# A change to a kernel

A Trainium2 kernel in raw Bass. Each change is traced through the code before it is run; then its result is given, and at the end why.

## The inputs

From the reference program:

~~~python
kernel_name = 'mk_seq_postln_d4_jaxref_r8_1d4ce8'
~~~

The reference program's inputs, by name, type and shape:

~~~text
L0_attn_x: float32 [8, 256, 256]
L0_attn_norm_scale: float32 [256]
L0_attn_in_proj_w: float32 [256, 1284]
L0_attn_conv_weight: float32 [4, 512]
L0_attn_conv_bias: float32 [512]
L0_attn_A_log: float32 [4]
L0_attn_dt_bias: float32 [4]
L0_attn_D: float32 [512]
L0_attn_out_proj_w: float32 [512, 256]
L0_ffn_w_gate: int8 [256, 1024]
L0_ffn_w_up: int8 [256, 1024]
L0_ffn_w_down: int8 [1024, 256]
L0_ffn_s_gate: float32 [1024]
L0_ffn_s_up: float32 [1024]
L0_ffn_s_down: float32 [256]
L1_attn_w_qkv: float32 [256, 6144]
L1_attn_w_o: float32 [2048, 256]
L1_ffn_gate_w: float32 [32, 256]
L1_ffn_Wg: float32 [32, 256, 96]
L1_ffn_Wu: float32 [32, 256, 96]
L1_ffn_Wd: float32 [32, 96, 256]
L1_ffn_cWg: float32 [16, 256, 128]
L1_ffn_cWu: float32 [16, 256, 128]
L1_ffn_cWd: float32 [16, 128, 256]
L2_attn_in_proj_w: float32 [1024, 256]
L2_attn_conv_w: float32 [512, 4]
L2_attn_conv_b: float32 [512]
L2_attn_x_proj_w: float32 [160, 512]
L2_attn_dt_proj_w: float32 [512, 128]
L2_attn_dt_proj_b: float32 [512]
L2_attn_A_log: float32 [512, 16]
L2_attn_D: float32 [512]
L2_attn_out_proj_w: float32 [256, 512]
L2_ffn_w_gate_up: float32 [2048, 256]
L2_ffn_w_proj: float32 [256, 1024]
L3_attn_ln1_g: float32 [256]
L3_attn_ln1_b: float32 [256]
L3_attn_ln2_g: float32 [256]
L3_attn_ln2_b: float32 [256]
L3_attn_wq: float32 [256, 256]
L3_attn_bq: float32 [256]
L3_attn_wkv: float32 [256, 32]
L3_attn_bkv: float32 [32]
L3_attn_wo: float32 [256, 256]
L3_attn_bo: float32 [256]
L3_attn_wfc: float32 [256, 1024]
L3_attn_bfc: float32 [1024]
L3_attn_wproj: float32 [1024, 256]
L3_attn_bproj: float32 [256]
L3_ffn_W_router: float32 [256, 8]
L3_ffn_W_gate: float32 [256, 688]
L3_ffn_W_up: float32 [256, 688]
L3_ffn_W_down: float32 [688, 256]
L3_ffn_sA_gate: float32 [256, 8]
L3_ffn_sB_gate: float32 [8, 688]
L3_ffn_sA_up: float32 [256, 8]
L3_ffn_sB_up: float32 [8, 688]
L3_ffn_sA_down: float32 [688, 8]
L3_ffn_sB_down: float32 [8, 256]
L3_ffn_A_gate: float32 [8, 256, 8]
L3_ffn_B_gate: float32 [8, 8, 688]
L3_ffn_A_up: float32 [8, 256, 8]
L3_ffn_B_up: float32 [8, 8, 688]
L3_ffn_A_down: float32 [8, 688, 8]
L3_ffn_B_down: float32 [8, 8, 256]
L3_ffn_expert_bias: float32 [8]
~~~

## The kernel

This version passes the check below. Parts that the changes do not touch are left out, as marked.

~~~python
from contextlib import ExitStack
import concourse.bass as bass
from concourse import mybir
P = 128
F32 = mybir.dt.float32
F32R = mybir.dt.float32r
BF16 = mybir.dt.bfloat16
I32 = mybir.dt.int32
I8 = mybir.dt.int8
ALU = mybir.AluOpType
ACT = mybir.ActivationFunctionType
AX_X = mybir.AxisListType.X
ITEMS, SEQ, D = 8, 256, 256
NT = SEQ // P
KC = D // P
# ... lines 16 to 22 left out
        self.X, self.ident, self.half, self.eps = shared.X, shared.ident, shared.half, shared.eps
        self.xin = self.sb("xin", [P, NT, D])
        self.xT = [self.sb(f"xT{p}", [P, KC, SEQ]) for p in range(2)]
# ... lines 26 to 30 left out
        self.rstd = self.sb("rstd", [P, NT])
# ... lines 32 to 37 left out
    def semaphores(self, names):
        return [self.ctx.enter_context(self.nc.semaphore(f"{self.name}_{n}", num=self.free_sems.pop(0))) for n in names.split()]
    def sb(self, n, shape, dt=F32):
        return self.ctx.enter_context(self.nc.sbuf_tensor(f"{self.name}_{n}", shape, dt))
# ... lines 42 to 57 left out
def stage(ph, pool, i):
    pool.wait_ge(ph.x_turned, i)
    ph.nc.gpsimd.tensor_copy(ph.xin[:, :, :], ph.X[:, i]).then_inc(ph.x_staged, 1)
def turn(ph, pe, i, bank=None):
    bank = bank or ph.T
    pe.wait_ge(ph.x_staged, i + 1)
    pe.wait_ge(ph.xT_ready, i)
    for kc in range(KC):
        for j in range(NT):
            last = ph.nc.tensor.transpose(bank[:, kc * SEQ + j * P:kc * SEQ + (j + 1) * P],
                                          ph.xin[:, j, kc * P:(kc + 1) * P], ph.ident[:, :])
    last.then_inc(ph.x_turned, 1)
def keep(ph, act, i, p):
    act.wait_ge(ph.x_turned, i + 1)
    ph.nc.scalar.copy(ph.xT[p][:, :, :].rearrange("p k t -> p (k t)"), ph.T[:, :]).then_inc(ph.xT_ready, 1)
def keep_high(ph, act, i, high, bank=None):
# ... lines 74 to 76 left out
def keep_low(ph, dve, i, high, low, ready, bank=None):
# ... lines 78 to 81 left out
def add_and_stats(ph, dve, i, y, times=None):
# ... lines 83 to 85 left out
        ph.nc.vector.scalar_tensor_tensor(out=ph.r[:, :, :], in0=ph.X[:, i], scalar=times, in1=y,
                                          op0=ALU.mult, op1=ALU.add).then_inc(ph.y_added, 1)
# ... lines 88 to 96 left out
def rstd(ph, pool, i):
    pool.wait_ge(ph.var_ready, (i + 1) * NT)
    ph.nc.gpsimd.tensor_tensor(ph.vpe[:, :], ph.mv[:, :, 1], ph.eps[:, :], ALU.add).then_inc(ph.eps_added, 1)
    pool.wait_ge(ph.eps_added, i + 1)
    ph.nc.gpsimd.tensor_tensor(ph.rstd[:, :], ph.vpe[:, :], ph.half[:, :], ALU.pow).then_inc(ph.rstd_ready, 1)
def normalize(ph, dve, i):
    dve.wait_ge(ph.rstd_ready, i + 1)
    for j in range(NT):
        ph.nc.vector.tensor_scalar(ph.X[:, i, j], ph.r[:, j, :], ph.mv[:, j, 0:1], ph.rstd[:, j:j + 1],
                                   ALU.subtract, ALU.mult).then_inc(ph.x_done, 1)
def l0_attn(nc, sh, w):
    DI = w["L0_attn_out_proj_w"].shape[0]
    NH = w["L0_attn_A_log"].shape[0]
    NS = (w["L0_attn_in_proj_w"].shape[1] - 2 * DI - NH) // 2
    CONV = w["L0_attn_conv_weight"].shape[1]
    FC = DI // P
# ... lines 113 to 119 left out
        ph = Phase(nc, ctx, "l0a", sh)
# ... lines 121 to 129 left out
        wi = ph.sb("wi", [P, KC, 2 * DI + NH + 2 * NS])
        wo = ph.sb("wo", [P, FC, D])
        nsb = ph.sb("nsb", [P, D])
        Db = ph.sb("Db", [P, DI])
        cw = ph.sb("cw", [P, CONV, FC])
# ... lines 135 to 146 left out
        cv = ph.sb("cv", [P, FC, SEQ])
        xs = ph.sb("xs", [P, FC, SEQ])
# ... lines 149 to 163 left out
        yg = ph.sb("yg", [P, NT, DI])
        ygT = ph.sb("ygT", [P, NT, FC, P])
# ... lines 166 to 520 left out
    FC = FF // P
    with ExitStack() as ctx:
        ph = Phase(nc, ctx, "l0f", sh)
# ... lines 524 to 552 left out
            def item(i, p, first=False):
                stage(ph, pool, i + 1)
                if not first:
                    rstd(ph, pool, i - 1)
# ... lines 557 to 627 left out
            def residual(k):
                dve.wait_ge(ph.y_ready, k + 1)
                for j in range(NT):
                    nc.vector.tensor_tensor(ys[:, j, :], ph.Y[:, j * D:(j + 1) * D], sd[:, :], ALU.mult).then_inc(ph.x_done, 1)
                dve.wait_ge(ph.x_done, k * 2 * NT + NT)
                add_and_stats(ph, dve, k, ys[:, :, :])
# ... lines 634 to 665 left out
def product(pe, out, parts, first=True, last=True, **more):
    passes = [(a, b) for lh, ll, rh, rl in parts for a, b in ((lh, rh), (lh, rl), (ll, rh)) if a is not None and b is not None]
    for n, (a, b) in enumerate(passes):
        ins = pe.matmul(out, a, b, start=(first and n == 0), stop=(last and n == len(passes) - 1), **more)
    return ins
def l1_attn(nc, sh, w):
# ... lines 672 to 674 left out
    with ExitStack() as ctx:
        ph = Phase(nc, ctx, "l1a", sh)
# ... lines 677 to 688 left out
        wo = ph.sb("wo", [P, NH, D], F32R)
# ... lines 690 to 744 left out
            def item(i, p, steps, first=False):
                stage(ph, pool, i + 1)
                if not first:
                    rstd(ph, pool, i - 1)
# ... lines 749 to 856 left out
        def _(dve):
# ... lines 858 to 862 left out
            def residual(k, q):
                dve.wait_ge(ph.y_ready, k + 1)
                add_and_stats(ph, dve, k, YB[q][:, :].rearrange("p (j n) -> p j n", j=NT))
# ... lines 866 to 932 left out
def l1_ffn(nc, sh, w):
    E, _, EI = w["L1_ffn_Wg"].shape
    SE, _, SI = w["L1_ffn_cWg"].shape
    TOPK = 4
# ... lines 937 to 940 left out
    TT = ITEMS * NT
    ROOM = TT * P
    TILES = (TT * P * TOPK - E) // P + E
    XL, YO, YG = 6, 4, 4
    with ExitStack() as ctx:
        ph = Phase(nc, ctx, "l1f", sh)
# ... lines 947 to 977 left out
        back = ph.sb("back", [P, TT, TOPK], mybir.dt.uint32)
# ... lines 979 to 1005 left out
        yg = [flat[:, n * room:(n + 1) * room].rearrange("p (j k d) -> p j k d", j=NT, k=TOPK) for n in range(YG)]
# ... lines 1007 to 1017 left out
        def _(sp):
# ... lines 1019 to 1022 left out
            for dst, name, width in ((wL, "", EI), (wS, "c", SI)):
                for n, half in ((0, "Wg"), (1, "Wu")):
                    src = w["L1_ffn_" + name + half].rearrange("e (k p) i -> k p e i", p=P)
# ... lines 1026 to 1216 left out
        def _(dve):
# ... lines 1218 to 1220 left out
            for i in range(ITEMS):
                t0, t1 = i * NT, (i + 1) * NT
# ... lines 1223 to 1257 left out
            for n, (edge, what) in enumerate(((end_e, end_e), (end_e, n_e), (start_e, n_e))):
                ins = nc.vector.scalar_tensor_tensor(out=begun[:, n, :], in0=edge[:, :], scalar=tau[:, 0:1], in1=what[:, :],
# ... lines 1260 to 1305 left out
            nc.vector.tensor_scalar(back[:, :, :], top[:, :, 0:TOPK], -1.0, None, ALU.add).then_inc(back_ready, 1)
# ... lines 1307 to 1321 left out
            for i in range(ITEMS):
                dve.wait_ge(ph.x_done, i * NT)
                dve.wait_ge(gathered[i % YG], 16 * NT * TOPK * (i // YG + 1))
                for k in range(TOPK):
                    for j in range(NT):
# ... lines 1327 to 1329 left out
                        nc.vector.scalar_tensor_tensor(out=ph.r[:, j, :], in0=yg[i % YG][:, j, k, :], scalar=wk[:, t, k:k + 1],
                                                       in1=ph.r[:, j, :] if k else sh.X[:, i, j], op0=ALU.mult, op1=ALU.add
# ... lines 1332 to 1334 left out
                normalize(ph, dve, i)
def l2_attn(nc, sh, w):
    CONV, FC = w["L2_attn_conv_w"].shape[1:]
    DI = FC * P
    NS = w["L2_attn_A_log"].shape[1]
    R = w["L2_attn_dt_proj_w"].shape[0]
# ... lines 1341 to 1360 stand in the diff
        wo = ph.sb("wo", [P, FC, D])
        cw = ph.sb("cw", [P, CONV, FC])
        cb = ph.sb("cb", [P, FC])
# ... lines 1364 to 1372 stand in the diff
        diag = [ph.sb(f"diag{n}", [P, NT, NS, HP]) for n in range(2)]
# ... lines 1374 to 1393 stand in the diff
        def _(sp):
            for dst, name in ((cw[:, :, :], "L2_attn_conv_w"), (cb[:, :], "L2_attn_conv_b"), (db[:, :], "L2_attn_dt_proj_b"),
                              (Dc[:, :], "L2_attn_D")):
                sp.dma_start(dst, w[name]).then_inc(small_loaded, 16)
            sp.dma_start(An[:, :, :], w["L2_attn_A_log"].rearrange("(c p) n -> p c n", p=P)).then_inc(small_loaded, 16)
            sp.dma_start(wi[:, :, :], w["L2_attn_in_proj_w"].rearrange("(k p) n -> p k n", p=P)).then_inc(w_loaded, 16)
            sp.dma_start(wx[:, :, :], w["L2_attn_x_proj_w"].rearrange("(k p) n -> p k n", p=P)).then_inc(w_loaded, 16)
# ... lines 1401 to 1414 stand in the diff
                pool.wait_ge(dB_ready, (k - 1) * NU)
            nc.gpsimd.tensor_tensor(diag[q][:, j], id64[:, None, :].to_broadcast([P, NS, HP]),
# ... lines 1417 to 1435 stand in the diff
                    if u == 0:
# ... lines 1437 to 1494 stand in the diff
                for c in range(FC):
                    last = nc.tensor.transpose(F[j][:, c * P:(c + 1) * P], dx[:, c, j * P:(j + 1) * P], sh.ident[:, :])
                last.then_inc(dx_turned, 1)
        def pe_dB(pe, i, u, q, first=False):
            c, s0 = u // HU, u % HU * UN
            if u == 0:
                pe.wait_ge(dxT_kept, (i + 1) * NT)
                pe.wait_ge(diag_ready, (i + 1) * NT)
            if not first or u >= 2:
                pe.wait_ge(scanned, i * NU + u - 1)
            out = dB[u % 2][:, :].rearrange("p (n t) -> p n t", t=SEQ)
            for swap in range(2):
                if swap:
                    pe.wait_ge(half_dB, (i * NU + u + 1) * 2)
                for j in range(NT):
                    for a, m in ((0, 2 * swap), (HP, 2 - 2 * swap)):
                        last = nc.tensor.matmul(out[:, m:m + 2, j * P + a:j * P + a + HP], dxT[q][a:a + HP, j, c * P:(c + 1) * P],
                                                diag[q][a:a + HP, j, s0 + m:s0 + m + 2, :], start=True, stop=True)
# ... lines 1513 to 1519 stand in the diff
                if not first:
# ... lines 1521 to 1527 stand in the diff
                for j in range(NT):
# ... lines 1529 to 1657 stand in the diff
                    act.wait_ge(delta_ready, i + 1)
                if not first or u >= RING:
                    act.wait_ge(scanned, i * NU + u - RING + 1)
                for n in range(UN):
# ... lines 1662 to 1732 stand in the diff
            dve.wait_ge(a_exp, 1)
            nc.vector.tensor_scalar(An[:, :, :], An[:, :, :], -1.0, None, ALU.mult).then_inc(a_ready, 1)
            for pair in range(2):
# ... lines 1736 to 1741 stand in the diff
                for j in range(NT):
                    nc.vector.tensor_tensor(yg[:, j, :], YS[j][:, :], sz[q][:, j, :], ALU.mult).then_inc(yg_ready, 1)
# ... lines 1744 to 1750 stand in the diff
                    if not first or u >= RING:
# ... lines 1752 to 1774 stand in the diff
def l2_ffn(nc, sh, w):
    GROUP = 64
    FF = w["L2_ffn_w_proj"].shape[1]
    FC = FF // P
    RT = 2 * FC
    NR = RT + KC * FF // D
    NG = NR * D // GROUP
    with ExitStack() as ctx:
        ph = Phase(nc, ctx, "l2f", sh)
        (w_loaded, ones_ready, wb_ready, abs_ready, sum_ready, scale_ready, sign_ready, above_ready, signed_ready,
         hat_ready, diff_ready, q_ready, w_turned, w_kept, gu_ready, silu_ready, gu_used, sq_ready, ss_ready, ms_ready,
         inv_ready, xl_ready, ah_ready, al_ready, sq_added) = ph.semaphores(
            "w_loaded ones_ready wb_ready abs_ready sum_ready scale_ready sign_ready above_ready signed_ready hat_ready "
# ... lines 1788 to 1794 left out
        scale = ph.sb("scale", [P, NG], BF16)
# ... lines 1796 to 1811 left out
        WT = [GU[n][:, :].bitcast(BF16).rearrange("p (m t) -> p m t", t=P) for n in range(2)]
# ... lines 1813 to 1825 left out
        def _(pool):
            nc.gpsimd.memset(ones[:, :], 1.0).then_inc(ones_ready, 1)
            nc.gpsimd.tensor_copy(identb[:, :], ph.ident[:, :]).then_inc(ones_ready, 1)
# ... lines 1829 to 1915 left out
        def _(act):
# ... lines 1917 to 1920 left out
            for n in range(len(TURNS) // 8):
                act.wait_ge(w_turned, n + 1)
                src = WT[n % 2][:, :, :].rearrange("p m t -> p (m t)")
# ... lines 1924 to 1929 left out
            def item(i, p, first=False):
                for step in range(FC + 1):
                    if step < FC:
                        f = step
                        act.wait_ge(gu_ready, i * FC + f + 1)
                        if not first or f >= 2:
                            act.wait_ge(gu_used, i * FC + f - 1)
                        nc.scalar.activation(gs[:, f % 2, :], GU[f % NB][:, 0:SEQ], ACT.Silu).then_inc(silu_ready, 1)
                    if step >= 1:
                        f = step - 1
                        act.wait_ge(gu_used, i * FC + f + 1)
                        if f == 0 and not first:
                            act.wait_ge(ph.y_ready, i - 1)
                        nc.scalar.copy(ah[p][:, f, :], a[:, f, :]).then_inc(ah_ready, 1)
                    if step == 5:
                        keep_high(ph, act, i + 1, xh[1 - p])
# ... lines 1946 to 1951 left out
        def _(dve):
# ... lines 1953 to 1975 left out
            def residual(k):
                dve.wait_ge(inv_ready, k + 1)
                dve.wait_ge(ph.y_ready, k + 1)
                for j in range(NT):
                    nc.vector.scalar_tensor_tensor(out=ph.r[:, j, :], in0=ph.Y[:, j * D:(j + 1) * D], scalar=inv[:, j:j + 1],
                                                   in1=ph.X[:, k, j], op0=ALU.mult, op1=ALU.add).then_inc(ph.y_added, 1)
                dve.wait_ge(ph.y_added, (k + 1) * NT)
                mean_and_variance(ph, dve, k)
# ... lines 1984 to 2014 left out
def l3_attn(nc, sh, w):
# ... lines 2016 to 2019 left out
    FC = FF // P
    SCALE = float(HD) ** -0.5
    assert SCALE == 0.25
    ST = [(0, h, 4, P) for h in range(0, NH, 4)] + [(1, h, 2, 2 * P) for h in range(0, NH, 2)]
    NS = len(ST)
    with ExitStack() as ctx:
        ph = Phase(nc, ctx, "l3a", sh)
# ... lines 2027 to 2038 left out
        wo = ph.sb("wo", [P, KC, D])
# ... lines 2040 to 2126 left out
            def item(i, first=False):
                if not first:
                    second_norm(i - 1)
                rsqrt(pool, var1_ready, eps1_added, rstd1_ready, mv1, vp1, rs1, i + 1)
                pool.wait_ge(r1_ready, i * NT)
                nc.gpsimd.tensor_tensor(wait_carrier[:, :], ph.half[:, 0:1], ph.half[:, 0:1], ALU.add)
                for j in range(NT):
                    nc.gpsimd.tensor_tensor(xb[:, j, :], ph.X[:, i, j], bo[:, :], ALU.add).then_inc(xb_ready, 1)
                keys(pool, i + 1)
                if not first:
                    rstd(ph, pool, i - 1)
# ... lines 2138 to 2144 left out
        def qkv(pe, k, q):
            pe.wait_ge(ph.xT_ready, k + 1)
            xT = ph.xT[q]
# ... lines 2148 to 2351 left out
            def residual(k):
                dve.wait_ge(xrb_ready, (k + 1) * NT)
                dve.wait_ge(ph.y_ready, k + 1)
                dve.wait_ge(ph.x_done, k * NT)
                nc.vector.tensor_tensor(ph.r[:, :, :], xr[:, :, :], ph.Y[:, :].rearrange("p (j n) -> p j n", j=NT), ALU.add
                                        ).then_inc(ph.y_added, 1)
                dve.wait_ge(ph.y_added, k + 1)
                mean_and_variance(ph, dve, k)
# ... lines 2360 to 2417 left out
def l3_ffn(nc, sh, w):
    _, E, R = w["L3_ffn_A_gate"].shape
    FF = w["L3_ffn_W_gate"].shape[1]
    CH = [(f, min(P, FF - f * P)) for f in range((FF + P - 1) // P)]
    FC = len(CH)
    FULL = FF // P
    TAIL = FF - FULL * P
    TOPK = 2
# ... lines 2426 to 2429 left out
        ph = Phase(nc, ctx, "l3f", sh)
# ... lines 2431 to 2642 left out
def program(nc, w, out, phases=None):
    with ExitStack() as ctx:
        sh = Shared()
        sh.X = ctx.enter_context(nc.sbuf_tensor("X", [P, ITEMS + 1, NT, D], F32))
        sh.ident = ctx.enter_context(nc.sbuf_tensor("ident", [P, P], F32))
        sh.half = ctx.enter_context(nc.sbuf_tensor("minus_half", [P, NT], F32))
        sh.eps = ctx.enter_context(nc.sbuf_tensor("eps", [P, NT], F32))
# ... lines 2650 to 2703 left out
~~~

## The check

Each version is built for the chip and then run in the instruction-level simulator with its race detector on. The run must end, and the outputs must be finite and agree with the reference within bounds. A version can fail by a data race, a semaphore race, a deadlock, NaN or inf, wrong values, a read of memory that it has not written, or a refusal by the build. The simulator fills memory that was never written with NaN and refuses most reads of bytes that still belong to an earlier tile.

## Change 1, to the kernel above

~~~diff
--- before.py
+++ after.py
@@ -1341,20 +1341,22 @@
     UN = 4
     HU = NS // UN
     NU = FC * HU
-    RING = 4
-    LAG = 2
-    TAPS = CONV * FC
+    RING = 8
+    LEAD = 4
+    LAG = 3
+    TAPS = (CONV - 1) * FC
     HP = P // 2
     with ExitStack() as ctx:
         ph = Phase(nc, ctx, "l2a", sh)
         (w_loaded, small_loaded, a_exp, a_ready, cleared, xp_ready, conv_step, xs_ready, z_ready, z_kept, low_ready,
-         lo_kept, c_kept, b_kept, c_stored, cb_ready, diag_ready, dt_ready, abs_ready, relu_ready, e_ready, w1_ready,
+         lo_kept, bc_kept, b_turned, b_kept, c_stored, cb_ready, diag_ready, abs_ready, relu_ready, e_ready, w1_ready,
          corr_ready, base_ready, ln_ready, log_ready, delta_ready, dx_ready, dx_turned, dxT_kept, dA_ready, dB_ready,
-         scanned, hc_ready, sum_ready, xD_ready, yg_ready, yg_turned, ygT_kept, id64_ready, half_dB) = ph.semaphores(
+         scanned, hc_ready, sum_ready, xD_ready, yg_ready, yg_turned, ygT_kept, id64_ready, tap_ready, half_dB) = ph.semaphores(
             "w_loaded small_loaded a_exp a_ready cleared xp_ready conv_step xs_ready z_ready z_kept low_ready lo_kept "
-            "c_kept b_kept c_stored cb_ready diag_ready dt_ready abs_ready relu_ready e_ready w1_ready corr_ready "
+            "bc_kept b_turned b_kept c_stored cb_ready diag_ready abs_ready relu_ready e_ready w1_ready corr_ready "
             "base_ready ln_ready log_ready delta_ready dx_ready dx_turned dxT_kept dA_ready dB_ready scanned hc_ready "
-            "sum_ready xD_ready yg_ready yg_turned ygT_kept id64_ready half_dB")
+            "sum_ready xD_ready yg_ready yg_turned ygT_kept id64_ready tap_ready half_dB")
+        dt_ready = ph.semaphores("dt_ready0 dt_ready1")
         wi = ph.sb("wi", [P, KC, 2 * DI])
         wx = ph.sb("wx", [P, FC, R + 2 * NS])
         wdt = ph.sb("wdt", [P, DI])
@@ -1364,9 +1366,8 @@
         db = ph.sb("db", [P, FC])
         Dc = ph.sb("Dc", [P, FC])
         An = ph.sb("An", [P, FC, NS])
-        cv = ph.sb("cv", [P, FC, SEQ])
         xs = ph.sb("xs", [P, FC, SEQ])
-        xD = ph.sb("xD", [P, FC, SEQ])
+        xD = [ph.sb(f"xD{n}", [P, FC, SEQ]) for n in range(2)]
         sz = [ph.sb(f"sz{n}", [P, NT, DI]) for n in range(2)]
         delta = [ph.sb(f"delta{n}", [P, FC, SEQ]) for n in range(2)]
         dxT = [ph.sb(f"dxT{n}", [P, NT, DI]) for n in range(2)]
@@ -1374,20 +1375,20 @@
         id64 = ph.sb("id64", [P, HP])
         Cb = [ph.sb(f"Cb{n}", [P, NS, SEQ]) for n in range(2)]
         lo = ph.sb("lo", [P, SEQ])
-        cr = ph.sb("cr", [NS, SEQ])
+        bc = ph.sb("bc", [P, SEQ])
         Bt = ph.sb("Bt", [P, NT, NS])
         t1 = ph.sb("t1", [P, FC, SEQ])
         t2 = ph.sb("t2", [P, FC, SEQ])
-        t3 = cv
-        dx = t1
+        dx = cv = t1
         dA = [ph.sb(f"dA{n}", [P, UN, SEQ]) for n in range(RING)]
         hb = [ph.sb(f"hb{n}", [P, UN, SEQ]) for n in range(RING)]
         yg = ph.sb("yg", [P, NT, DI])
-        ygT = ph.sb("ygT", [P, FC, SEQ])
+        ygT = t2
         c_dram = nc.dram_tensor("c_rows", (2, NS * SEQ), F32).ap()
         F = [ph.T, ph.Y]
         dB = [ctx.enter_context(nc.psum_tensor(f"l2a_dB{n}", [P, UN * SEQ], F32)) for n in range(2)]
         YS = [ph.ps(f"YS{n}") for n in range(NT)]
+        pair_of = lambda t, h: t[:, h * 2:h * 2 + 2, :].rearrange("p a b -> p (a b)")
         flat = lambda t: t[:, :, :].rearrange("p a b -> p (a b)")
         block = ctx.enter_context(nc.Block())
         @block.sync
@@ -1401,14 +1402,14 @@
             sp.dma_start(wdt[:, :], w["L2_attn_dt_proj_w"]).then_inc(w_loaded, 16)
             sp.dma_start(wo[:, :, :], w["L2_attn_out_proj_w"].rearrange("(k p) n -> p k n", p=P)).then_inc(w_loaded, 16)
             def spread(k, q):
-                sp.wait_ge(c_kept, k + 1)
-                sp.dma_start(c_dram[q].rearrange("(n t) -> n t", n=NS), cr[:, :]).then_inc(c_stored, 16)
+                sp.wait_ge(bc_kept, k + 1)
+                sp.dma_start(c_dram[q].rearrange("(n t) -> n t", n=NS), bc[NS:2 * NS, :]).then_inc(c_stored, 16)
                 sp.wait_ge(c_stored, 16 * (k + 1))
                 sp.wait_ge(hc_ready, max(k - 1, 0) * NU)
                 sp.dma_start(flat(Cb[q]), row(c_dram[q])).then_inc(cb_ready, 16)
-            for k in range(ITEMS + 1):
+            for k in range(ITEMS):
                 spread(k, k % 2)
-            sp.wait_ge(cb_ready, 16 * (ITEMS + 1))
+            sp.wait_ge(cb_ready, 16 * ITEMS)
         def pool_diag(pool, k, q, j):
             pool.wait_ge(b_kept, k + 1)
             if not (isinstance(k, int) and k < 2):
@@ -1417,19 +1418,19 @@
                                     Bt[:, j, :, None].to_broadcast([P, NS, HP]), ALU.mult).then_inc(diag_ready, 1)
         def pool_dx(pool, k, q):
             pool.wait_ge(delta_ready, k + 1)
-            pool.wait_ge(log_ready, k + 1)
             nc.gpsimd.tensor_tensor(dx[:, :, :], delta[q][:, :, :], xs[:, :, :], ALU.mult).then_inc(dx_ready, 1)
         @block.gpsimd
         def _(pool):
             for n in range(RING):
                 nc.gpsimd.memset(dA[n][:, :, 0:1], 0.0).then_inc(cleared, 1)
+            nc.gpsimd.memset(bc[:, :], 0.0).then_inc(cleared, 1)
             stage(ph, pool, 0)
+            stage(ph, pool, 1)
             pool.wait_ge(id64_ready, 2)
             for j in range(NT):
                 pool_diag(pool, 0, 0, j)
             pool_dx(pool, 0, 0)
-            def item(i, p, first=False):
-                stage(ph, pool, i + 1)
+            def item(i, p, first=False, ahead=2):
                 for u in range(NU):
                     s0 = u % HU * UN
                     h = hb[u % RING]
@@ -1437,58 +1438,58 @@
                         pool.wait_ge(cb_ready, 16 * (i + 1))
                     pool.wait_ge(scanned, i * NU + u + 1)
                     nc.gpsimd.tensor_tensor(h[:, :, :], h[:, :, :], Cb[p][:, s0:s0 + UN, :], ALU.mult).then_inc(hc_ready, 1)
-                    if u == 8:
+                    if u == 1 and ahead == 2:
+                        stage(ph, pool, i + 2)
+                    if u == 8 and not first:
+                        rstd(ph, pool, i - 1)
+                    if u == 9 and ahead:
                         pool_diag(pool, i + 1, 1 - p, 0)
-                    if u == 9:
+                    if u == 10 and ahead:
                         pool_diag(pool, i + 1, 1 - p, 1)
-                    if u == 11:
+                    if u == 11 and ahead:
                         pool_dx(pool, i + 1, 1 - p)
-                    if u == 13 and not first:
-                        rstd(ph, pool, i - 1)
             item(0, 0, first=True)
             item(1, 1)
-            with pool.Fori(1, ITEMS // 2) as it:
+            with pool.Fori(1, ITEMS // 2 - 1) as it:
                 for p in range(2):
                     item(it * 2 + p, p)
+            item(ITEMS - 2, 0, ahead=1)
+            item(ITEMS - 1, 1, ahead=0)
             rstd(ph, pool, ITEMS - 1)
-        def pe_turn(pe, k):
-            pe.wait_ge(dxT_kept, k * NT)
-            turn(ph, pe, k, F[0])
-        def pe_x(pe, k, q):
+        def pe_x(pe, k, q, pair):
             pe.wait_ge(ph.xT_ready, k + 1)
-            for c in range(FC):
+            pe.wait_ge(dxT_kept, k * NT - 1 + pair if not isinstance(k, int) else max(k * NT - 1 + pair, 0))
+            for c in (pair * 2, pair * 2 + 1):
                 for kc in range(KC):
-                    last = nc.tensor.matmul(F[c // 2][:, c % 2 * SEQ:(c % 2 + 1) * SEQ], wi[:, kc, c * P:(c + 1) * P],
+                    last = nc.tensor.matmul(F[pair][:, c % 2 * SEQ:(c % 2 + 1) * SEQ], wi[:, kc, c * P:(c + 1) * P],
                                             ph.xT[q][:, kc, :], start=(kc == 0), stop=(kc == KC - 1))
-                last.then_inc(xp_ready, 1)
-        def pe_z(pe, k, q):
-            for j in range(NT):
-                pe.wait_ge(conv_step, k * TAPS + (j + 1) * TAPS // 2)
-                for kc in range(KC):
-                    last = nc.tensor.matmul(F[j][:, :], ph.xT[q][:, kc, j * P:(j + 1) * P], wi[:, kc, DI:2 * DI],
-                                            start=(kc == 0), stop=(kc == KC - 1))
-                last.then_inc(z_ready, 1)
+            last.then_inc(xp_ready, 1)
+        def pe_z(pe, k, q, j):
+            pe.wait_ge(conv_step, k * TAPS + (j + 1) * (TAPS // 2))
+            for kc in range(KC):
+                last = nc.tensor.matmul(F[j][:, :], ph.xT[q][:, kc, j * P:(j + 1) * P], wi[:, kc, DI:2 * DI],
+                                        start=(kc == 0), stop=(kc == KC - 1))
+            last.then_inc(z_ready, 1)
         def pe_low(pe, k):
             pe.wait_ge(xs_ready, (k + 1) * FC)
-            pe.wait_ge(z_kept, k * NT + 1)
             for c in range(FC):
-                nc.tensor.matmul(F[0][:, 0:SEQ], wx[:, c, 0:R], xs[:, c, :], start=(c == 0), stop=(c == FC - 1))
+                nc.tensor.matmul(F[1][:, 0:SEQ], wx[:, c, 0:R], xs[:, c, :], start=(c == 0), stop=(c == FC - 1))
+        def pe_bc(pe, k):
             for c in range(FC):
-                nc.tensor.matmul(F[0][0:NS, SEQ:2 * SEQ], wx[:, c, R + NS:R + 2 * NS], xs[:, c, :],
-                                 start=(c == 0), stop=(c == FC - 1))
-            pe.wait_ge(z_kept, (k + 1) * NT)
+                last = nc.tensor.matmul(F[1][0:2 * NS, SEQ:2 * SEQ], wx[:, c, R:R + 2 * NS], xs[:, c, :],
+                                        start=(c == 0), stop=(c == FC - 1))
+            last.then_inc(low_ready, 1)
+        def pe_turn_b(pe, k):
+            pe.wait_ge(lo_kept, k + 1)
+            pe.wait_ge(bc_kept, k + 1)
             for j in range(NT):
-                for c in range(FC):
-                    last = nc.tensor.matmul(F[1][:, j * NS:(j + 1) * NS], xs[:, c, j * P:(j + 1) * P], wx[:, c, R:R + NS],
-                                            start=(c == 0), stop=(c == FC - 1))
-            last.then_inc(low_ready, 1)
-        def pe_dt(pe, k):
-            pe.wait_ge(lo_kept, k + 1)
-            pe.wait_ge(c_kept, k + 1)
-            pe.wait_ge(b_kept, k + 1)
-            for c in range(FC):
-                nc.tensor.matmul(F[c // 2][:, c % 2 * SEQ:(c % 2 + 1) * SEQ], wdt[:, c * P:(c + 1) * P], lo[:, :],
-                                 start=True, stop=True).then_inc(dt_ready, 1)
+                last = nc.tensor.transpose(F[1][:, j * P:(j + 1) * P], bc[:, j * P:(j + 1) * P], sh.ident[:, :])
+            last.then_inc(b_turned, 1)
+        def pe_dt(pe, k, pair):
+            for c in (pair * 2, pair * 2 + 1):
+                last = nc.tensor.matmul(F[pair][:, c % 2 * SEQ:(c % 2 + 1) * SEQ], wdt[:, c * P:(c + 1) * P], lo[:, :],
+                                        start=True, stop=True)
+            last.then_inc(dt_ready[pair], 1)
         def pe_dx(pe, k):
             pe.wait_ge(dx_ready, k + 1)
             for j in range(NT):
@@ -1513,7 +1514,7 @@
                         if swap == 0 and j == NT - 1:
                             last.then_inc(half_dB, 1)
             last.then_inc(dB_ready, 1)
-        def pe_sum(pe, i, u, first=False):
+        def pe_sum(pe, i, u, q, first=False):
             c, s0 = u // HU, u % HU * UN
             if u == 0:
                 pe.wait_ge(xD_ready, i + 1)
@@ -1521,7 +1522,7 @@
                     pe.wait_ge(yg_ready, i * NT)
             if s0 == 0:
                 for j in range(NT):
-                    nc.tensor.matmul(YS[j][:, c * P:(c + 1) * P], xD[:, c, j * P:(j + 1) * P], sh.ident[:, :],
+                    nc.tensor.matmul(YS[j][:, c * P:(c + 1) * P], xD[q][:, c, j * P:(j + 1) * P], sh.ident[:, :],
                                      is_transpose=True, start=True, stop=False)
             pe.wait_ge(hc_ready, i * NU + u + 1)
             for n in range(UN):
@@ -1529,129 +1530,173 @@
                     last = nc.tensor.matmul(YS[j][:, c * P:(c + 1) * P], hb[u % RING][:, n, j * P:(j + 1) * P], sh.ident[:, :],
                                             is_transpose=True, start=False, stop=(s0 + n == NS - 1))
             last.then_inc(sum_ready, 1)
-        def pe_turn_back(pe, k):
+        def pe_turn_back(pe, k, j):
             pe.wait_ge(yg_ready, (k + 1) * NT)
-            for j in range(NT):
-                for c in range(FC):
-                    last = nc.tensor.transpose(F[j][:, c * P:(c + 1) * P], yg[:, j, c * P:(c + 1) * P], sh.ident[:, :])
-                last.then_inc(yg_turned, 1)
-        def pe_project(pe, k):
+            pe.wait_ge(ygT_kept, k * NT + j)
+            for c in range(FC):
+                last = nc.tensor.transpose(F[0][:, c * P:(c + 1) * P], yg[:, j, c * P:(c + 1) * P], sh.ident[:, :])
+            last.then_inc(yg_turned, 1)
+        def pe_project(pe, k, j):
             pe.wait_ge(ygT_kept, (k + 1) * NT)
-            for j in range(NT):
-                for c in range(FC):
-                    last = nc.tensor.matmul(F[0][:, j * D:(j + 1) * D], ygT[:, c, j * P:(j + 1) * P], wo[:, c, :],
-                                            start=(c == 0), stop=(c == FC - 1))
-            last.then_inc(ph.y_ready, 1)
+            for c in range(FC):
+                last = nc.tensor.matmul(F[0][:, j * D:(j + 1) * D], ygT[:, c, j * P:(j + 1) * P], wo[:, c, :],
+                                        start=(c == 0), stop=(c == FC - 1))
+            if j == NT - 1:
+                last.then_inc(ph.y_ready, 1)
         @block.tensor
         def _(pe):
-            pe_turn(pe, 0)
+            turn(ph, pe, 0, F[1])
             pe.wait_ge(w_loaded, 16 * 4)
-            pe_x(pe, 0, 0)
-            pe_z(pe, 0, 0)
+            pe_x(pe, 0, 0, 0)
+            pe_x(pe, 0, 0, 1)
+            pe_z(pe, 0, 0, 0)
+            pe_z(pe, 0, 0, 1)
+            pe.wait_ge(z_kept, NT)
+            turn(ph, pe, 1, F[1])
+            pe.wait_ge(ph.xT_ready, 2)
             pe_low(pe, 0)
-            pe_dt(pe, 0)
-            pe.wait_ge(relu_ready, FC)
+            pe_bc(pe, 0)
+            pe_turn_b(pe, 0)
+            pe_dt(pe, 0, 0)
+            pe.wait_ge(b_kept, 1)
+            pe_dt(pe, 0, 1)
             pe_dx(pe, 0)
+            pe_x(pe, 1, 1, 0)
             pe_dB(pe, 0, 0, 0, first=True)
-            def item(i, p, first=False):
+            pe_x(pe, 1, 1, 1)
+            def item(i, p, first=False, ahead=2):
+                k, q = i + 1, 1 - p
                 for u in range(NU):
                     if u + 1 < NU:
                         pe_dB(pe, i, u + 1, p, first)
-                    else:
-                        pe_dB(pe, i + 1, 0, 1 - p)
-                    if u == 2:
-                        pe_x(pe, i + 1, 1 - p)
+                    elif ahead:
+                        pe_dB(pe, k, 0, q)
+                    if u < 2 and not first:
+                        pe_sum(pe, i - 1, NU - 2 + u, q)
                     if u >= LAG:
-                        pe_sum(pe, i, u - LAG, first)
-                    elif not first:
-                        pe_sum(pe, i - 1, NU + u - LAG)
-                    if u == 1:
-                        pe_turn(pe, i + 1)
-                    if u == 5:
-                        pe_z(pe, i + 1, 1 - p)
-                    if u == 6:
-                        pe_low(pe, i + 1)
-                    if u == 7:
-                        pe_dt(pe, i + 1)
-                    if u == 9 and not first:
-                        pe.wait_ge(relu_ready, (i + 2) * FC)
-                        pe_turn_back(pe, i - 1)
-                    if u == 11 and not first:
-                        pe_project(pe, i - 1)
-                    if u == 13:
-                        if first:
-                            pe.wait_ge(relu_ready, (i + 2) * FC)
-                        else:
+                        pe_sum(pe, i, u - LAG, p, first)
+                    if u == NU - 1:
+                        pe_sum(pe, i, u - LAG + 1, p, first)
+                    if u < 2 and ahead:
+                        pe_z(pe, k, q, u)
+                    if u in (3, 4) and not first:
+                        pe.wait_ge(z_kept, (i + 1) * NT + (NT if ahead else 0))
+                        pe_turn_back(pe, i - 1, u - 3)
+                    if u == 3 and ahead:
+                        pe.wait_ge(z_kept, (i + 2) * NT)
+                        if ahead == 2:
+                            turn(ph, pe, i + 2, F[1])
+                    if u == 4 and ahead:
+                        if ahead == 2:
+                            pe.wait_ge(ph.xT_ready, i + 3)
+                        pe_low(pe, k)
+                    if u == 5 and ahead:
+                        pe_bc(pe, k)
+                    if u in (5, 6) and not first:
+                        pe_project(pe, i - 1, u - 5)
+                    if u == 7 and ahead:
+                        pe_turn_b(pe, k)
+                    if u == 8 and ahead:
+                        pe.wait_ge(b_kept, i + 2)
+                        pe_dt(pe, k, 1)
+                        if not first:
                             pe.wait_ge(ph.y_added, i)
-                        pe_dx(pe, i + 1)
+                        pe_dt(pe, k, 0)
+                    if u == 13 and ahead:
+                        pe_dx(pe, k)
+                    if u >= 14 and ahead == 2:
+                        pe_x(pe, i + 2, p, u - 14)
             item(0, 0, first=True)
             item(1, 1)
-            with pe.Fori(1, ITEMS // 2) as it:
+            with pe.Fori(1, ITEMS // 2 - 1) as it:
                 for p in range(2):
                     item(it * 2 + p, p)
-            for u in range(NU - LAG, NU):
-                pe_sum(pe, ITEMS - 1, u)
-            pe.wait_ge(dxT_kept, (ITEMS + 1) * NT)
-            pe_turn_back(pe, ITEMS - 1)
-            pe_project(pe, ITEMS - 1)
+            item(ITEMS - 2, 0, ahead=1)
+            item(ITEMS - 1, 1, ahead=0)
+            for u in range(NU - 2, NU):
+                pe_sum(pe, ITEMS - 1, u, 1)
+            for j in range(NT):
+                pe_turn_back(pe, ITEMS - 1, j)
+            for j in range(NT):
+                pe_project(pe, ITEMS - 1, j)
+        def act_tap(act, k, pair):
+            act.wait_ge(xp_ready, k * 2 + pair + 1)
+            act.wait_ge(dx_turned, k * NT)
+            for c in (pair * 2, pair * 2 + 1):
+                nc.scalar.activation(cv[:, c, :], F[pair][:, c % 2 * SEQ:(c % 2 + 1) * SEQ], ACT.Copy,
+                                     scale=cw[:, CONV - 1, c:c + 1]).then_inc(tap_ready, 1)
         def act_silu(act, k, q):
             act.wait_ge(dx_ready, k)
             for c in range(FC):
                 act.wait_ge(conv_step, k * TAPS + c // 2 * (TAPS // 2) + TAPS // 2 - 1 + c % 2)
                 nc.scalar.activation(xs[:, c, :], cv[:, c, :], ACT.Silu, bias=cb[:, c:c + 1]).then_inc(xs_ready, 1)
+            if not (isinstance(k, int) and k < 2):
+                act.wait_ge(yg_ready, (k - 1) * NT)
             for j in range(NT):
                 act.wait_ge(z_ready, k * NT + j + 1)
                 nc.scalar.activation(sz[q][:, j, :], F[j][:, :], ACT.Silu).then_inc(z_kept, 1)
         def act_low(act, k):
             act.wait_ge(low_ready, k + 1)
-            act.wait_ge(dt_ready, k * FC)
-            nc.scalar.copy(lo[:, :], F[0][:, 0:SEQ]).then_inc(lo_kept, 1)
             act.wait_ge(c_stored, 16 * k)
-            nc.scalar.copy(cr[:, :], F[0][0:NS, SEQ:2 * SEQ]).then_inc(c_kept, 1)
+            nc.scalar.copy(bc[0:2 * NS, :], F[1][0:2 * NS, SEQ:2 * SEQ]).then_inc(bc_kept, 1)
+            for pair in range(2):
+                act.wait_ge(dt_ready[pair], k)
+            nc.scalar.copy(lo[:, :], F[1][:, 0:SEQ]).then_inc(lo_kept, 1)
+        def act_b(act, k):
+            act.wait_ge(b_turned, k + 1)
             act.wait_ge(diag_ready, k * NT)
-            nc.scalar.copy(Bt[:, :, :].rearrange("p j n -> p (j n)"), F[1][:, 0:NT * NS]).then_inc(b_kept, 1)
+            nc.scalar.copy(Bt[:, :, :], F[1][:, 0:SEQ].rearrange("p (j n) -> p j n", j=NT)[:, :, 0:NS]).then_inc(b_kept, 1)
         def act_parts(act, k, q):
             act.wait_ge(dx_turned, k * NT)
-            for c in range(FC):
-                act.wait_ge(dt_ready, k * FC + (c // 2 + 1) * 2)
+            for c in (2, 3, 0, 1):
+                act.wait_ge(dt_ready[c // 2], k + 1)
                 raw = F[c // 2][:, c % 2 * SEQ:(c % 2 + 1) * SEQ]
                 nc.scalar.activation(t1[:, c, :], raw, ACT.Abs, bias=db[:, c:c + 1]).then_inc(abs_ready, 1)
                 nc.scalar.activation(delta[q][:, c, :], raw, ACT.Relu, bias=db[:, c:c + 1]).then_inc(relu_ready, 1)
             act.wait_ge(abs_ready, (k + 1) * FC)
-            nc.scalar.activation(t2[:, :, :], t1[:, :, :], ACT.Exp, scale=-1.0).then_inc(e_ready, 1)
+            act.wait_ge(relu_ready, (k + 1) * FC)
+            for h in range(2):
+                nc.scalar.activation(F[h][:, :], pair_of(t1, h), ACT.Exp, scale=-1.0).then_inc(e_ready, 1)
         def act_ln(act, k):
-            act.wait_ge(w1_ready, k + 1)
-            act.wait_ge(corr_ready, k + 1)
-            nc.scalar.activation(t2[:, :, :], t1[:, :, :], ACT.Ln).then_inc(ln_ready, 1)
+            act.wait_ge(w1_ready, (k + 1) * 2)
+            act.wait_ge(base_ready, k + 1)
+            for h in range(2):
+                nc.scalar.activation(F[h][:, :], pair_of(t2, h), ACT.Ln).then_inc(ln_ready, 1)
         def act_keep_dx(act, k, q):
             for j in range(NT):
                 act.wait_ge(dx_turned, k * NT + j + 1)
                 nc.scalar.copy(dxT[q][:, j, :], F[j][:, :]).then_inc(dxT_kept, 1)
-        def act_keep_yg(act, k):
+        def act_keep_yg(act, k, j):
             act.wait_ge(ph.y_ready, k)
-            for j in range(NT):
-                act.wait_ge(yg_turned, k * NT + j + 1)
-                nc.scalar.copy(ygT[:, :, j * P:(j + 1) * P], F[j][:, :].rearrange("p (c t) -> p c t", c=FC)).then_inc(ygT_kept, 1)
-        def act_skip(act, k):
+            act.wait_ge(yg_turned, k * NT + j + 1)
+            nc.scalar.copy(ygT[:, :, j * P:(j + 1) * P], F[0][:, :].rearrange("p (c t) -> p c t", c=FC)).then_inc(ygT_kept, 1)
+        def act_keep_x(act, k, q):
+            act.wait_ge(ph.x_turned, k + 1)
+            nc.scalar.copy(ph.xT[q][:, :, :].rearrange("p k t -> p (k t)"), F[1][:, :]).then_inc(ph.xT_ready, 1)
+        def act_skip(act, k, q):
             for c in range(FC):
-                last = nc.scalar.activation(xD[:, c, :], xs[:, c, :], ACT.Copy, scale=Dc[:, c:c + 1])
+                last = nc.scalar.activation(xD[q][:, c, :], xs[:, c, :], ACT.Copy, scale=Dc[:, c:c + 1])
             last.then_inc(xD_ready, 1)
         @block.scalar
         def _(act):
             for a in (0, HP):
                 nc.scalar.copy(id64[a:a + HP, :], sh.ident[a:a + HP, a:a + HP]).then_inc(id64_ready, 1)
-            keep(ph, act, 0, 0)
+            act_keep_x(act, 0, 0)
             act.wait_ge(small_loaded, 16 * 5)
             nc.scalar.activation(An[:, :, :], An[:, :, :], ACT.Exp).then_inc(a_exp, 1)
+            act_tap(act, 0, 0)
+            act_tap(act, 0, 1)
             act_silu(act, 0, 0)
+            act_keep_x(act, 1, 1)
+            act.wait_ge(cleared, RING + 1)
             act_low(act, 0)
+            act_b(act, 0)
             act_parts(act, 0, 0)
             act_ln(act, 0)
             act.wait_ge(xs_ready, FC)
-            act_skip(act, 0)
+            act_skip(act, 0, 0)
             act_keep_dx(act, 0, 0)
             act.wait_ge(a_ready, 1)
-            act.wait_ge(cleared, RING)
             def exps(i, u, q, first=False):
                 c, s0 = u // HU, u % HU * UN
                 if u == 0:
@@ -1662,71 +1707,83 @@
                     last = nc.scalar.activation(dA[u % RING][:, n, 1:SEQ], delta[q][:, c, 1:SEQ], ACT.Exp,
                                                 scale=An[:, c, s0 + n:s0 + n + 1])
                 last.then_inc(dA_ready, 1)
-            exps(0, 0, 0, first=True)
-            def item(i, p, first=False):
+            for u in range(LEAD):
+                exps(0, u, 0, first=True)
+            act_tap(act, 1, 0)
+            def item(i, p, first=False, ahead=2):
+                k, q = i + 1, 1 - p
                 for u in range(NU):
-                    if u + 1 < NU:
-                        exps(i, u + 1, p, first)
-                    else:
-                        exps(i + 1, 0, 1 - p)
-                    if u == 1:
-                        keep(ph, act, i + 1, 1 - p)
-                    if u == 6:
-                        act_silu(act, i + 1, 1 - p)
-                    if u == 7:
-                        act_low(act, i + 1)
-                    if u == 8:
-                        act_parts(act, i + 1, 1 - p)
-                    if u == 9:
-                        act_ln(act, i + 1)
-                    if u == 10 and not first:
-                        act_keep_yg(act, i - 1)
-                    if u == 13:
-                        act_keep_dx(act, i + 1, 1 - p)
-                    if u == 15:
-                        act.wait_ge(sum_ready, i * NU + (FC - 1) * HU + 1)
-                        act_skip(act, i + 1)
+                    if u + LEAD < NU:
+                        exps(i, u + LEAD, p, first)
+                    elif ahead:
+                        exps(k, u + LEAD - NU, q)
+                    if u == 0 and ahead:
+                        act_tap(act, k, 1)
+                    if u == 2 and ahead:
+                        act_silu(act, k, q)
+                    if u == 3 and ahead == 2:
+                        act_keep_x(act, i + 2, p)
+                    if u in (4, 5) and not first:
+                        act_keep_yg(act, i - 1, u - 4)
+                    if u == 6 and ahead:
+                        act_low(act, k)
+                    if u == 7 and ahead:
+                        act_skip(act, k, q)
+                    if u == 8 and ahead:
+                        act_b(act, k)
+                    if u == 9 and ahead:
+                        act_parts(act, k, q)
+                    if u == 11 and ahead:
+                        act_ln(act, k)
+                    if u == 14 and ahead:
+                        act_keep_dx(act, k, q)
+                    if u == 15 and ahead == 2:
+                        act_tap(act, i + 2, 0)
             item(0, 0, first=True)
             item(1, 1)
-            with act.Fori(1, ITEMS // 2) as it:
+            with act.Fori(1, ITEMS // 2 - 1) as it:
                 for p in range(2):
                     item(it * 2 + p, p)
-            act_keep_yg(act, ITEMS - 1)
+            item(ITEMS - 2, 0, ahead=1)
+            item(ITEMS - 1, 1, ahead=0)
+            for j in range(NT):
+                act_keep_yg(act, ITEMS - 1, j)
         def dve_conv(dve, k, pair):
             base = k * TAPS + pair * (TAPS // 2)
-            if pair == 0:
-                dve.wait_ge(base_ready, k)
             n = 0
-            for back in range(CONV):
+            for back in range(1, CONV):
                 tap = CONV - 1 - back
                 for c in (pair * 2, pair * 2 + 1):
-                    src = F[pair][:, c % 2 * SEQ:(c % 2 + 1) * SEQ - back]
-                    if back == 0:
-                        dve.wait_ge(xp_ready, k * FC + pair * 2 + 2)
-                        ins = nc.vector.tensor_scalar(cv[:, c, :], src, cw[:, tap, c:c + 1], None, ALU.mult)
+                    if back == 1:
+                        dve.wait_ge(tap_ready, k * FC + pair * 2 + 2)
                     else:
                         dve.wait_ge(conv_step, base + n - 1)
-                        ins = nc.vector.scalar_tensor_tensor(out=cv[:, c, back:], in0=src, scalar=cw[:, tap, c:c + 1],
-                                                             in1=cv[:, c, back:], op0=ALU.mult, op1=ALU.add)
-                    ins.then_inc(conv_step, 1)
+                    nc.vector.scalar_tensor_tensor(out=cv[:, c, back:], in0=F[pair][:, c % 2 * SEQ:(c % 2 + 1) * SEQ - back],
+                                                   scalar=cw[:, tap, c:c + 1], in1=cv[:, c, back:],
+                                                   op0=ALU.mult, op1=ALU.add).then_inc(conv_step, 1)
                     n += 1
         def dve_plus(dve, k, q):
-            dve.wait_ge(e_ready, k + 1)
-            nc.vector.tensor_scalar(t1[:, :, :], t2[:, :, :], 1.0, None, ALU.add).then_inc(w1_ready, 1)
-            dve.wait_ge(w1_ready, k + 1)
-            dve.wait_ge(xs_ready, (k + 1) * FC)
-            nc.vector.scalar_tensor_tensor(out=t3[:, :, :], in0=t1[:, :, :], scalar=1.0, in1=t2[:, :, :],
-                                           op0=ALU.subtract, op1=ALU.subtract).then_inc(corr_ready, 1)
-            dve.wait_ge(corr_ready, k + 1)
             dve.wait_ge(relu_ready, (k + 1) * FC)
-            nc.vector.tensor_tensor(delta[q][:, :, :], delta[q][:, :, :], t3[:, :, :], ALU.subtract).then_inc(base_ready, 1)
+            for h in range(2):
+                dve.wait_ge(e_ready, k * 2 + h + 1)
+                nc.vector.tensor_scalar(pair_of(t2, h), F[h][:, :], 1.0, None, ALU.add).then_inc(w1_ready, 1)
+            for h in range(2):
+                dve.wait_ge(w1_ready, k * 2 + h + 1)
+                nc.vector.scalar_tensor_tensor(out=F[h][:, :], in0=pair_of(t2, h), scalar=1.0, in1=F[h][:, :],
+                                               op0=ALU.subtract, op1=ALU.subtract).then_inc(corr_ready, 1)
+            for h in range(2):
+                dve.wait_ge(corr_ready, k * 2 + h + 1)
+                last = nc.vector.tensor_tensor(pair_of(delta[q], h), pair_of(delta[q], h), F[h][:, :], ALU.subtract)
+            last.then_inc(base_ready, 1)
         def dve_delta(dve, k, q):
-            dve.wait_ge(ln_ready, k + 1)
-            nc.vector.scalar_tensor_tensor(out=t2[:, :, :], in0=t1[:, :, :], scalar=1.0, in1=t2[:, :, :],
-                                           op0=ALU.is_gt, op1=ALU.mult).then_inc(log_ready, 1)
-            dve.wait_ge(log_ready, k + 1)
-            dve.wait_ge(base_ready, k + 1)
-            nc.vector.tensor_tensor(delta[q][:, :, :], delta[q][:, :, :], t2[:, :, :], ALU.add).then_inc(delta_ready, 1)
+            for h in range(2):
+                dve.wait_ge(ln_ready, k * 2 + h + 1)
+                nc.vector.scalar_tensor_tensor(out=F[h][:, :], in0=pair_of(t2, h), scalar=1.0, in1=F[h][:, :],
+                                               op0=ALU.is_gt, op1=ALU.mult).then_inc(log_ready, 1)
+            for h in range(2):
+                dve.wait_ge(log_ready, k * 2 + h + 1)
+                last = nc.vector.tensor_tensor(pair_of(delta[q], h), pair_of(delta[q], h), F[h][:, :], ALU.add)
+            last.then_inc(delta_ready, 1)
         @block.vector
         def _(dve):
             dve.wait_ge(small_loaded, 16 * 5)
@@ -1736,6 +1793,7 @@
                 dve_conv(dve, 0, pair)
             dve_plus(dve, 0, 0)
             dve_delta(dve, 0, 0)
+            dve_conv(dve, 1, 0)
             def gate(k, q):
                 dve.wait_ge(sum_ready, (k + 1) * NU)
                 dve.wait_ge(yg_turned, k * NT)
@@ -1744,7 +1802,7 @@
             def residual(k):
                 dve.wait_ge(ph.y_ready, k + 1)
                 add_and_stats(ph, dve, k, F[0][:, :].rearrange("p (j n) -> p j n", j=NT))
-            def item(i, p, first=False):
+            def item(i, p, first=False, ahead=2):
                 for u in range(NU):
                     dve.wait_ge(dA_ready, i * NU + u + 1)
                     dve.wait_ge(dB_ready, i * NU + u + 1)
@@ -1752,23 +1810,27 @@
                         dve.wait_ge(sum_ready, i * NU + u - RING + 1)
                     nc.vector.tensor_tensor_scan(flat(hb[u % RING]), flat(dA[u % RING]), dB[u % 2][:, :], 0.0,
                                                  ALU.mult, ALU.add).then_inc(scanned, 1)
+                    if u == 0 and ahead:
+                        dve_conv(dve, i + 1, 1)
                     if u == 2 and not first:
                         gate(i - 1, 1 - p)
-                    if u in (3, 4):
-                        dve_conv(dve, i + 1, u - 3)
-                    if u == 9:
+                    if u == 7 and not first:
+                        residual(i - 1)
+                    if u == 10 and ahead:
                         dve_plus(dve, i + 1, 1 - p)
-                    if u == 11:
+                    if u == 11 and not first:
+                        normalize(ph, dve, i - 1)
+                    if u == 12 and ahead:
                         dve_delta(dve, i + 1, 1 - p)
-                    if u == 12 and not first:
-                        residual(i - 1)
-                    if u == 15 and not first:
-                        normalize(ph, dve, i - 1)
+                    if u == 15 and ahead == 2:
+                        dve_conv(dve, i + 2, 0)
             item(0, 0, first=True)
             item(1, 1)
-            with dve.Fori(1, ITEMS // 2) as it:
+            with dve.Fori(1, ITEMS // 2 - 1) as it:
                 for p in range(2):
                     item(it * 2 + p, p)
+            item(ITEMS - 2, 0, ahead=1)
+            item(ITEMS - 1, 1, ahead=0)
             gate(ITEMS - 1, 1)
             residual(ITEMS - 1)
             normalize(ph, dve, ITEMS - 1)
~~~

### Trace

1. Hunks in order.
   - Constants: `RING = 8`, `LEAD = 4`, `LAG = 3`, `TAPS = (CONV - 1) * FC`. Semaphores `c_kept` and `dt_ready` become `bc_kept`, `b_turned`, `tap_ready` and a pair `dt_ready[0..1]`.
   - Buffers: `cv`, `dx` and `t1` are one buffer, `ygT = t2`, `xD` is doubled, and `bc` replaces `cr`.
   - SP: stores C from `bc[NS:2*NS]`, 8 trips.
   - Pool: clears `bc`, stages two ahead, takes `rstd` at u 8, drops the `log_ready` wait.
   - PE: x, z, dt, turn-back and project are split, with F[1] used for turn, low, bc and B.
   - ACT: `act_tap`, Exp and Ln into F[h], `act_keep_x`, later order.
   - DVE: conv starts at back 1; softplus steps work in PSUM.
   - The loops cover items 2..5, with items 6 and 7 peeled by `ahead`.

2. Sizes: the F[pair] indexing needs FC=4, so DI=512. NU=16 with NS=16 and R=128 fits the `lo` and u indices; CONV=4 gives TAPS=12 (four taps assumed; the formulas hold otherwise). The name tuple and string match in order, 42 names plus two. The length of `free_sems` is left out.

3. SBUF bytes per partition, large items: X 18432, xin 2048, xT 4096, wi 8192, wx 2560, wdt 2048, wo 4096, xs 4096, xD 8192, sz 8192, delta 8192, dxT 8192, diag 16384, id64 256, Cb 32768, lo and bc 2048, Bt 128, t1 and t2 8192, dA 32768, hb 32768, yg 4096. That is 207744. ident 512, a likely 2048 for r, and An, cw and the small columns near 400 bring it to about 210700. The Trainium skill gives about 208 KiB usable, 212992. The margin is thin, and some phase buffers are left out, so this cannot be closed exactly. PSUM: T, Y, dB 4, YS 2 make 8 banks, as before.

4. Conv: does a tap land before its predecessor? n=0,1 wait `tap_ready, k * FC + pair * 2 + 2`; n=2 waits base+1 (step 0, same c), n=3 waits base+2. ACT silu for c=0 waits base+5 and c=1 base+6: exactly the last tap of each. `pe_z` waits 6 per bank, so F[j] has no reader left. Closed.

5. Does `cv = t1 = dx` clobber? `act_tap(k)` waits `dx_turned, k * NT`, so PE has read dx(k-1). Abs writes t1 after ACT waited `low_ready`, which PE posts after its own wait for silu's `xs_ready`, and silu waited for conv. Pool writes dx after `delta_ready`, which follows Ln, base and e, hence Exp's read of t1. The dropped `log_ready` wait guarded DVE's old read of t1; the log step now reads t2. Closed.

6. `ygT = t2`: `act_keep_yg(i-1)` writes at ACT u 4 and 5 of item i. DVE's last read of t2 was in `dve_delta(i)`, whose `delta_ready` ACT met in `exps(i,0)`. `dve_plus(i+1)` rewrites t2 at DVE u 10, after `residual(i-1)` at u 7 waited `y_ready`, which PE posts after its last read of ygT. Item 0 has no ygT. The tail is after all softplus work. Closed.

7. F[1] within item i. z(j=1) is kept: PE u 3 waits `z_kept, (i + 2) * NT`, then turns i+2. PE u 4 waits `xT_ready, i + 3` before `pe_low`; with ahead=1 only the z wait is needed. `pe_bc` writes another half of the bank after the low group is finished, so cleared bits harm nothing. ACT copies after `low_ready`; `pe_turn_b` waits `lo_kept` and `bc_kept`; `pe_dt(k,1)` waits `b_kept`. `pe_dx` waits `dx_ready`, after the last DVE use; `pe_x(.,1)` waits `dxT_kept`, k*2. Each hand-over has a wait.

8. F[0]: z(j=0) kept, turn-back j=0, then `ygT_kept, k * NT + j` gates j=1, then the project waits both copies, residual reads after `y_ready`, and `pe_dt(k,0)` waits `y_added, i`. Since `residual` raises y_added once per item after reading F[0], i means residual(i-1). In item 7 the z wait falls to 16, already met. Closed.

9. PSUM softplus: could ACT and DVE meet in a bank? Exp of F[1] runs while DVE reads F[0], a different bank. Exp starts after `abs_ready` and `relu_ready`. Ln waits `base_ready`, posted by the h=1 subtraction; h=0 precedes it on the DVE queue, which the Trainium skill calls strict FIFO. DVE reads h after its own `ln_ready`. The delta read-modify-write across base and log is ordered through Ln. Values: (w-1)-e, relu minus that, plus (w>1)*ln w, the same as before. Both engines write fp32 to PSUM, legal.

10. `bc`: rows 32..127 come from Pool's memset; ACT waits `cleared, RING + 1` = 9 before `act_low(0)`, so PE reads no unwritten bytes. Rewrites wait `c_stored, 16 * k`, and `act_b(k-1)` waited `b_turned`. B is rows 0..15, C rows 16..31, matching wx columns R and R+NS. `lo` waits both `dt_ready` at k.

11. Rings: exps(u) waits scanned u-7, scan u waits sum u-7: right for eight slots. Prologue exps 0..3 fill fresh slots. Sums: u 3..15 give 0..12, u 15 adds 13, the next item's u 0,1 add 14 and 15; the tail does them for item 7. `xD[q]` is rewritten at ACT u 7 after `low_ready`, which PE posts after the sums of i-1. `sz[q]` waits `yg_ready, (k - 1) * NT`, gate(k-2).

12. Deadlock, item i middle trip. ACT u 2 waits for gate(i-1) at DVE u 2, which needs sums 14 and 15 at PE u 0,1 and dB 2 at PE u 1; PE u 1's z wait is met by DVE's conv after scan 0. ACT u 9 needs dt[0] at PE u 8, which needs residual at DVE u 7, which needs project at PE u 6; dA 7 was issued at ACT u 3. ACT u 12 waits delta at DVE u 12, needing dA 12 from ACT u 8. PE u 13 waits dx from Pool u 11, needing scan 12 only. DVE u 15 conv waits the tap at ACT u 15, after `pe_x` at PE u 14, after dxT at ACT u 14. No cycle.

13. Ends: prologue pe_x(1,.,0) waits dxT_kept 1, tap(1,0) follows, and DVE's conv(1,0) precedes scan 0 without circularity, since exps 0..3 and the tap need no scan. Item 5 prepares x and tap of item 7; item 6 does its pair 1; item 7 prepares nothing. SP's 8 spreads match `cb_ready` 128.

14. The riskiest access is the F[0] rewrite by `pe_dt(k, 0)` after the residual's read, closed by `pe.wait_ge(ph.y_added, i)`; next is the reuse of t2, closed by `y_ready`. An open point is the SBUF margin with unseen small buffers. The forecast is a pass.

Verdict before the run: it passes the check (chance of passing: 77 in 100).

### Result

The version passed the check. It also gave the right result on a Trainium2 chip.

## Why change 1 passed

A near version deadlocked:

~~~text
DeadlockException: Deadlock detected!
simulate(): machine quiescent with 10 timeline(s) still parked — deadlock:
  Core 0: PE waits for PL, PL waits for ACT, ACT waits for PE.
  The program has branches, so an instruction said to be still to come may never run.
  Core 0: PE is stuck at I-21236 (EventSemaphore, just before kernel.py:67): l2a_x_staged (Sem120) is 1 and must be >= 2. PL I-20837 (TensorCopy, kernel.py:60) would add 1, but comes 3 instructions after I-20831, where PL is stuck; 4 more instructions would add to it.
[cut]
~~~

From that version to this one:

~~~diff
--- before.py
+++ after.py
@@ -1426,9 +1426,9 @@
             nc.gpsimd.memset(bc[:, :], 0.0).then_inc(cleared, 1)
             stage(ph, pool, 0)
+            stage(ph, pool, 1)
             pool.wait_ge(id64_ready, 2)
             for j in range(NT):
                 pool_diag(pool, 0, 0, j)
             pool_dx(pool, 0, 0)
-            stage(ph, pool, 1)
             def item(i, p, first=False, ahead=2):
                 for u in range(NU):
@@ -1631,4 +1631,6 @@
                 act.wait_ge(conv_step, k * TAPS + c // 2 * (TAPS // 2) + TAPS // 2 - 1 + c % 2)
                 nc.scalar.activation(xs[:, c, :], cv[:, c, :], ACT.Silu, bias=cb[:, c:c + 1]).then_inc(xs_ready, 1)
+            if not (isinstance(k, int) and k < 2):
+                act.wait_ge(yg_ready, (k - 1) * NT)
             for j in range(NT):
                 act.wait_ge(z_ready, k * NT + j + 1)
~~~

The place most easily broken is the prologue hand-over of item 1. PE runs `turn(ph, pe, 1, F[1])` before `pe_low(pe, 0)`, and `turn` waits for `x_staged` to reach 2. In this version `stage(ph, pool, 1)` follows `stage(ph, pool, 0)` directly. Its only wait is `x_turned` at 1, posted by `turn(ph, pe, 0, F[1])`, which needs only the first staging. So the second staging depends on nothing later.

The near version put that call after `pool_diag(pool, 0, 0, j)` and `pool_dx(pool, 0, 0)`. The message has PE stuck with `l2a_x_staged` at 1 where 2 is needed, and the adding TensorCopy three instructions behind the point where PL is stuck. Pool was likely held by `pool.wait_ge(b_kept, k + 1)`: two diag products and one dx product stood before the copy. `b_kept` comes from `act_b(act, 0)`, which on ACT's queue follows `act_keep_x(act, 1, 1)`. That waits for `x_turned` at 2, which PE posts at the end of the turn it is stuck in. This matches the printed cycle of PE, PL and ACT.

The rule comes from the code and the message: a producer queued behind a wait that depends on its own consumer never runs. In the steady loop `stage(ph, pool, i + 2)` sits at u 1, ahead of item i's diag and dx calls.

The trace in hindsight. The pass was reached without tracing what the near version shows to be the main risk. Step 12 ran only a middle trip. Step 13 took the prologue but left out `turn(ph, pe, 1, F[1])` and its `x_staged` wait at 2.

Step 12 is false in "dx from Pool u 11, needing scan 12 only": `pool_dx` also waits `delta_ready, k + 1`, posted by `dve_delta` at DVE u 12. No cycle follows, since that needs ACT's Ln at u 11 and dB 12 from PE u 11.

The counts of 42 names, 207744 bytes, `cleared` at 9 and `cb_ready` at 128 recount correctly. The result settles two doubts that rested on left-out lines: the SBUF margin in step 3 and the length of `free_sems` in step 2. CONV=4 follows from the printed shape of `L2_attn_conv_w`, [512, 4].

To carry over. When a change moves staging or prefetch one item further ahead, trace the prologue queue of each engine separately from the steady loop. Check that the producer of the early item does not stand behind a wait that needs the consumer of that item.
